# A change to a kernel

A Trainium2 kernel in raw Bass. Each change is traced through the code before it is run; then its result is given, and at the end why.

## The inputs

From the reference program:

~~~python
kernel_name = 'mk_vit_tower_d1_tok_img512_r4_0f24f9'
~~~

The reference program's inputs, by name, type and shape:

~~~text
x: float32 [64, 3, 196, 196]
L0_tok_W: float32 [128, 588]
L0_tok_b: float32 [128]
L0_tok_token: float32 [1, 128]
L0_tok_pos: float32 [197, 128]
L0_attn_Wk: float32 [128, 128]
L0_attn_bk: float32 [128]
L0_attn_Wv: float32 [128, 128]
L0_attn_bv: float32 [128]
L0_attn_Wq: float32 [128, 128]
L0_attn_bq: float32 [128]
L0_attn_Wo: float32 [128, 128]
L0_attn_bo: float32 [128]
L0_ffn_r_w1: float32 [128, 32]
L0_ffn_r_b1: float32 [32]
L0_ffn_r_w2: float32 [32, 3]
L0_ffn_r_b2: float32 [3]
L0_ffn_wq0: float32 [128, 128]
L0_ffn_wk0: float32 [128, 128]
L0_ffn_wv0: float32 [128, 128]
L0_ffn_wo0: float32 [128, 128]
L0_ffn_wq1: float32 [128, 128]
L0_ffn_wk1: float32 [128, 64]
L0_ffn_wv1: float32 [128, 64]
L0_ffn_wo1: float32 [128, 128]
L0_ffn_wq2: float32 [128, 128]
L0_ffn_wk2: float32 [128, 16]
L0_ffn_wv2: float32 [128, 16]
L0_ffn_wo2: float32 [128, 128]
~~~

## The kernel

This version passes the check below. Parts that the changes do not touch are left out, as marked.

~~~python
from contextlib import ExitStack
import concourse.bass as bass
from concourse import mybir
B, C, H, P, D = 64, 3, 196, 14, 128
N = H // P
S = N * N + 1
T = (S + 1) // 2
SP = 2 * T
IN = C * P * P
HEADS, DK = 8, 16
KV = (8, 4, 1)
ROWS = C * P
SHIFTS = 3
STEPS = (P + SHIFTS - 1) // SHIFTS
KROWS = SHIFTS * ROWS
LR, DECAY, EPS = 0.1, 0.9, 1e-05
RING = 16
BATCH = 4
SPLIT = 4
PAIRS = HEADS // 2
SIDE = SPLIT * DK
CHUNK = 2 * SP
# ... lines 23 to 25 left out
ALU = mybir.AluOpType
ACT = mybir.ActivationFunctionType
AX = mybir.AxisListType
class Image:
    def __init__(self, round_, ring):
        self.round, self.ring = round_, ring
    @property
    def i(self):
        return self.round * RING + self.ring
    def back(self, lag):
        return Image(self.round + (self.ring - lag) // RING, (self.ring - lag) % RING)
    def exists(self):
        return not isinstance(self.round, int) or 0 <= self.i < B
    def has(self, earlier):
        return not isinstance(self.round, int) or self.i >= earlier
    def use(self, places):
        return self.round * (RING // places) + self.ring // places + 1
def run_slots(slot, lag):
    for n in range(B + lag):
        slot(Image(n // RING, n % RING))
def two(ap):
    return ap.rearrange("p (t e) -> p t e", t=2)
def column(of):
    return of.rearrange("(d a) -> d a", a=1)
def keys(kt):
    return T if kt == 0 else S - T
SHIFTED, PATCHED, TURNED, ADDED, ROUTED = 2, 3, 4, 5, 9
PROJECTED, STACKED, MAXED, TOPPED, MIXING, ENDING, STORED = 10, 11, 12, 13, 14, 15, 16
IMGS, TURNS = 4, 8
def tower(nc, ins, out):
    with ExitStack() as ctx:
        sb = lambda name, shape, dt=F32: ctx.enter_context(nc.sbuf_tensor(name, shape, dt))
        sem = lambda name: ctx.enter_context(nc.semaphore(name))
        image = ins["x"]
        ident = sb("ident", [128, 128])
        w_rows, w_perm = sb("w_rows", [128, IN]), sb("w_perm", [128, STEPS, 128])
        w_tok = sb("w_tok", [128, STEPS, D])
        pos_rows, plus_rows, add_rows = sb("pos_rows", [T, 2, D]), sb("plus_rows", [T, 2, D]), sb("add_rows", [T, 2, D])
# ... lines 64 to 68 left out
        wo_attn, w_kq, w_vo = sb("wo_attn", [D, D]), sb("w_kq", [D, D]), sb("w_vo", [D, D])
# ... lines 70 to 76 left out
        raw = [[sb(f"raw{i}{k}", [D, D if k in "qo" else n * DK]) for k in ("qk" if n == HEADS else "qkv")]
               for i, n in enumerate(KV)]
        sets = sb("sets", [D, len(KV) * 4 * D])
        img = [sb(f"img{j}", [KROWS, N * H]) for j in range(IMGS)]
        cols = [sb(f"cols{j}", [KROWS, STEPS, SP]) for j in range(2)]
        h0 = sb("h0", [T, 2 * D])
        xhat1 = [sb(f"xhat1_{j}", [T, 2, D]) for j in range(2)]
        x1t, zt, ut = sb("x1t", [D, SP]), sb("zt", [D, SP]), sb("ut", [D, SP])
# ... lines 85 to 115 left out
        ps = ctx.enter_context(nc.psum_tensor("ps", [128, 8, 512], F32))
        M0, E0, MIX, CX, CY, CZ = 0, 2, 4, 5, 6, 7
        w_rows_in, tok_in, attn_in, ffn_in = sem("w_rows_in"), sem("tok_in"), sem("attn_in"), sem("ffn_in")
        pool_step, dve_step, pe_step, dve_inner = sem("pool_step"), sem("dve_step"), sem("pe_step"), sem("dve_inner")
        w_tok_ready, add_ready, mask_ready, w_kq_ready, w_vo_ready = (
            sem(x) for x in ("w_tok_ready", "add_ready", "mask_ready", "w_kq_ready", "w_vo_ready"))
        picks_set = sem("picks_set")
        img_padded, pads_ready, x_pads_ready, half_ready, cols_padded = (
            sem(x) for x in ("img_padded", "pads_ready", "x_pads_ready", "half_ready", "cols_padded"))
        picks_ready, halves_set, ones_set, sets_built, w1_ready = (
            sem(x) for x in ("picks_ready", "halves_set", "ones_set", "sets_built", "w1_ready"))
        img_in = [sem(f"img_in{j}") for j in range(IMGS)]
        img_shifted = [sem(f"img_shifted{j}") for j in range(IMGS)]
        cols_ready, patches_done, h0_ready, stats1_done, mv1_done = (
            sem(x) for x in ("cols_ready", "patches_done", "h0_ready", "stats1_done", "mv1_done"))
        var1_done, rstd1_done, scaled1_done, shift1_done, norm1_done, kept = (
            sem(x) for x in ("var1_done", "rstd1_done", "scaled1_done", "shift1_done", "norm1_done", "kept"))
        turned1, x1t_ready, z_done, z_ready, scores_done, att_ready = (
# ... lines 134 to 137 left out
        hid_done, hid_ready, log_done, log_ready, e_ready, chosen_ready, route_step = (
            sem(x) for x in ("hid_done", "hid_ready", "log_done", "log_ready", "e_ready", "chosen_ready", "route_step"))
# ... lines 140 to 144 left out
        qk_done, hi_ready, lo_ready = sem("qk_done"), sem("hi_ready"), sem("lo_ready")
        v_done, v_ready = sem("v_done"), sem("v_ready")
        m_done, m_read, split_hi, split_done = (sem(x) for x in ("m_done", "m_read", "split_hi", "split_done"))
        top_turned, top_ready = sem("top_turned"), sem("top_ready")
        e_done, exp_done, pv_done = sem("e_done"), sem("exp_done"), sem("pv_done")
        mix_ready, mix_rowed, rsum_done, mixed_ready = (sem(x) for x in ("mix_ready", "mix_rowed", "rsum_done", "mixed_ready"))
        mixed_turned, mixed_t_ready, fin_done, h2_ready = (sem(x) for x in ("mixed_turned", "mixed_t_ready", "fin_done", "h2_ready"))
        IMG_DMAS, SHIFT_DMAS, STACK_DMAS = 16 * C, 16 * (SHIFTS - 1), 16 * SPLIT
        block = ctx.enter_context(nc.Block())
        def batch_of(b):
            return b.round * (RING // BATCH) + b.ring // BATCH + 1
        @block.sync
        def _(sp):
            sp.dma_start(w_rows[:, :], ins["L0_tok_W"]).then_inc(w_rows_in, 16)
            sp.wait_ge(img_padded, IMGS)
            def shift(b):
                place = img[b.ring % IMGS]
                sp.wait_ge(img_in[b.ring % IMGS], IMG_DMAS * b.use(IMGS))
                for g in range(1, SHIFTS):
                    width = N * H - g * STEPS
                    sp.dma_start(place[g::SHIFTS, 0:width],
                                 place[0::SHIFTS, g * STEPS:N * H]).then_inc(img_shifted[b.ring % IMGS], 16)
            def stack_up(b):
                sp.wait_ge(lo_ready, b.i + 1)
                if b.has(4):
                    sp.wait_ge(e_done, 8 * b.i - 24)
                for s, (q_half, k_half) in enumerate(((0, 2), (0, 3), (1, 2), (1, 3))):
                    sp.dma_start(stack[b.ring % 4][s:2 * SIDE:SPLIT, :, :, :].bitcast(F32),
                                 qk[b.ring % 2][:, q_half:k_half + 1:k_half - q_half, :].bitcast(F32)
                                 ).then_inc(stacked[b.ring % 4], 16)
            def store(b):
                sp.wait_ge(h2_ready, b.i + 1)
                for t in range(2):
                    sp.dma_start(out[bass.ds(b.i, 1), t * T:t * T + keys(t), :].rearrange("a s e -> (a s) e"),
                                 h1[b.ring][0:keys(t), t, :]).then_inc(stored[b.ring], 16)
            def load(b):
                if b.has(IMGS):
                    sp.wait_ge(cols_ready, b.i - IMGS + 1)
                for c in range(C):
                    src = image[bass.ds(b.i, 1), c, :, :].rearrange("a (i p) w -> (a p) i w", p=P)
                    r0 = SHIFTS * P * c
                    sp.dma_start(img[b.ring % IMGS][r0:r0 + SHIFTS * P:SHIFTS, 0:N * H].rearrange("p (i w) -> p i w", w=H),
                                 src).then_inc(img_in[b.ring % IMGS], 16)
            def ffn_weights(i):
                set_of = sets[:, i * 4 * D:(i + 1) * 4 * D].rearrange("p (w e) -> p w e", w=4)
                sp.dma_start(raw[i][0][:, :], ins[f"L0_ffn_wq{i}"]).then_inc(ffn_in, 16)
                sp.dma_start(raw[i][1][:, :], ins[f"L0_ffn_wk{i}"]).then_inc(ffn_in, 16)
                v_to = set_of[:, 2, :] if KV[i] == HEADS else raw[i][2][:, :]
                sp.dma_start(v_to, ins[f"L0_ffn_wv{i}"]).then_inc(ffn_in, 16)
                sp.dma_start(set_of[:, 3, :], ins[f"L0_ffn_wo{i}"]).then_inc(ffn_in, 16)
            def routing_weights():
                for to, name in ((r_w1, "r_w1"), (r_w2, "r_w2")):
                    sp.dma_start(to[:, :], ins[f"L0_ffn_{name}"]).then_inc(ffn_in, 16)
                sp.dma_start(r_b1[:, :], column(ins["L0_ffn_r_b1"])).then_inc(ffn_in, 16)
                sp.dma_start(r_b2[:, :], ins["L0_ffn_r_b2"].rearrange("(a k) -> a k", a=1)).then_inc(ffn_in, 16)
            def slot(n):
                shifted = n.back(SHIFTED)
                if isinstance(n.round, int) and n.i == 1:
                    shifted = n.back(1)
                if isinstance(n.round, int) and n.i == SHIFTED:
                    shifted = Image(-1, 0)
                plan = [(shift, shifted), (stack_up, n.back(STACKED)), (store, n.back(STORED)),
                        (load, n)]
                for step, b in plan:
                    if b.exists():
                        step(b)
                if 2 <= n.i < 2 + len(KV):
                    ffn_weights(n.i - 2)
                if n.i == 2 + len(KV):
                    routing_weights()
            run_slots(slot, STORED)
            for j in range(RING):
                sp.wait_ge(stored[j], 32 * B // RING)
        @block.gpsimd
        def _(pool):
# ... lines 220 to 258 left out
            def weights_of(b):
                which = pool.value_load(choice[0:1, b.ring:b.ring + 1], min_val=0, max_val=len(KV) - 1)
                return pool.snap(which * 4 * D)
# ... lines 262 to 285 left out
            def spread2(b):
                pool.wait_ge(mv2_done, b.i + 1)
                nc.gpsimd.tensor_tensor(var2[:, :], mv2[:, :, 1], eps[:, :], ALU.add).then_inc(var2_done, 1)
                pool.wait_ge(var2_done, b.i + 1)
                if b.has(1):
                    pool.wait_ge(norm2_done, b.i)
                nc.gpsimd.tensor_tensor(rstd2[:, :], var2[:, :], half[:, :], ALU.pow).then_inc(rstd2_done, 1)
# ... lines 293 to 309 left out
            def keep_h0(b):
                pool.wait_ge(attn_in, 16 * 9)
                pool.wait_ge(h0_ready, b.i + 1)
                if b.has(RING):
                    pool.wait_ge(stored[b.ring], 32 * b.round)
                nc.gpsimd.tensor_tensor(h1[b.ring][:, :, :], two(h0[:, :]), bo_rows[:, :, :], ALU.add).then_inc(kept, 1)
            def slot(n):
                plan = [(copy_qk, n.back(PROJECTED)), (copy_v, n.back(TOPPED)), (spread2, n.back(ADDED)),
                        (normalise1, n.back(PATCHED)), (keep_h0, n.back(PATCHED))]
                for step, b in plan:
                    if b.exists():
                        step(b)
                if ROUTED - len(KV) <= n.i < ROUTED:
                    build_set(n.i - ROUTED + len(KV))
            run_slots(slot, TOPPED)
        @block.tensor
        def _(pe):
# ... lines 327 to 336 left out
            for t in range(2):
                last = nc.tensor.matmul(ps[0:T, CY, t * T:(t + 1) * T], power_wide[:, t, :], ident[0:T, 0:T],
                                        start=True, stop=True)
            last.then_inc(pe_step, 1)
            pe.wait_ge(dve_step, 3)
            nc.tensor.matmul(ps[:, CZ, 0:D], w_bias[1][:, :], w_bias[0][:, :], start=True, stop=True)
            nc.tensor.matmul(ps[:, CZ, D:2 * D], w_bias[2][:, :], wo_attn[:, :], start=True, stop=True).then_inc(pe_step, 1)
            pe.wait_ge(pads_ready, 1)
            pe.wait_ge(picks_ready, 1)
            pe.wait_ge(w_tok_ready, 1)
            def patches(b, t):
                if t == 0:
                    pe.wait_ge(cols_ready, b.i + 1)
                    if b.has(1):
                        pe.wait_ge(h0_ready, b.i)
                    last_qk = b.back(PROJECTED + 1 - PATCHED)
                    if last_qk.exists():
                        pe.wait_ge(lo_ready, last_qk.i + 1)
                for s in range(STEPS):
                    last = nc.tensor.matmul(ps[0:T, CX, t * D:(t + 1) * D],
                                            cols[b.ring % 2][:, s, t * T:(t + 1) * T], w_tok[0:KROWS, s, :],
                                            start=(s == 0), stop=(s == STEPS - 1))
                if t == 1:
                    last.then_inc(patches_done, 1)
            def turn_normed1(b):
                pe.wait_ge(norm1_done, b.i + 1)
                if b.has(1):
                    pe.wait_ge(u_ready, b.i)
                else:
                    pe.wait_ge(w_vo_ready, 1)
                for t in range(2):
                    last = nc.tensor.transpose(ps[:, CY, t * T:(t + 1) * T], xhat1[b.ring % 2][:, t, :], ident[0:T, 0:T])
                last.then_inc(turned1, 1)
            def project_z(b):
                pe.wait_ge(x1t_ready, b.i + 1)
                topped = b.back(TOPPED - TURNED)
                if topped.exists():
                    pe.wait_ge(top_ready, topped.i + 1)
                nc.tensor.matmul(ps[:, CY, 0:SP], w_kq[:, :], x1t[:, :], start=True, stop=True).then_inc(z_done, 1)
            def scores(b):
                pe.wait_ge(z_ready, b.i + 1)
                routing = b.back(ROUTED - TURNED)
                if routing.ring % BATCH == 0 and routing.exists():
                    pe.wait_ge(hid_ready, batch_of(routing))
                nc.tensor.matmul(ps[0:T, CY, 0:SP], zt[:, 0:T], x1t[:, :], start=True, stop=True)
                nc.tensor.matmul(ps[0:T, CY, SP:SP + T], zt[:, T:SP], x1t[:, T:SP],
                                 start=True, stop=True).then_inc(scores_done, 1)
            def weigh(b):
                pe.wait_ge(att_ready, b.i + 1)
                xhat = xhat1[b.ring % 2]
# ... lines 387 to 409 left out
            def route_hidden(b):
                pe.wait_ge(x2t_ready, b.i + BATCH)
                ended = b.back(ENDING - ROUTED)
                if ended.exists():
# ... lines 414 to 417 left out
                nc.tensor.matmul(ps[0:D // 4, MIX, 400:400 + BATCH], r_w1_mean[:, :], sums[:, b.ring % TURNS:b.ring % TURNS + BATCH],
                                 start=True, stop=True).then_inc(hid_done, 1)
            def route_logits(b):
                turned = b.back(TURNED - ROUTED)
                if not turned.exists():
                    pe.wait_ge(hid_ready, batch_of(b))
                for j in range(BATCH):
                    at = 400 + j * len(KV)
                    last = nc.tensor.matmul(ps[0:1, MIX, at:at + len(KV)], hidden[:, j:j + 1], r_w2[:, :],
                                            start=True, stop=True)
                last.then_inc(log_done, 1)
            def project_qk(b):
                pe.wait_ge(w_copied, b.i + 1)
                topped = b.back(TOPPED - PROJECTED)
                if topped.exists():
                    pe.wait_ge(v_ready, topped.i + 1)
                else:
                    pe.wait_ge(h0_ready, b.i + 1 + PROJECTED - PATCHED)
# ... lines 436 to 526 left out
            def turn_mixed(b):
                pe.wait_ge(mixed_ready, b.i + 1)
                for t in range(2):
                    last = nc.tensor.transpose(ps[:, CZ, SP + t * T:SP + (t + 1) * T], mixed[:, t, :], ident[0:T, 0:T])
                last.then_inc(mixed_turned, 1)
# ... lines 532 to 541 left out
            def slot(n):
                patched, turned, added = n.back(PATCHED), n.back(TURNED), n.back(ADDED)
                projected, maxed, topped = n.back(PROJECTED), n.back(MAXED), n.back(TOPPED)
                mixing, ending = n.back(MIXING), n.back(ENDING)
                routing = n.back(ROUTED) if n.back(ROUTED).ring % BATCH == 0 else Image(-1, 0)
                plan = [
                    (max_scores, maxed, 0), (key_scores, mixing, 0),
                    (attend_out, added), (turn_top, topped), (turn_normed1, turned), (patches, patched, 0),
                    (mix_values, ending, 1),
                    (max_scores, maxed, 1), (key_scores, mixing, 1),
                    (patches, patched, 1), (project_z, turned), (row_mix, ending), (route_hidden, routing),
                    (max_scores, maxed, 2), (key_scores, mixing, 2),
                    (scores, turned), (route_logits, routing), (project_v, topped), (turn_normed2, added),
                    (turn_mixed, ending), (mix_values, mixing, 0),
                    (max_scores, maxed, 3), (key_scores, mixing, 3),
                    (project_qk, projected), (weigh, turned), (project_out, ending),
                ]
                filling = [
                    (patches, patched, 0), (attend_out, added), (patches, patched, 1), (turn_normed1, turned),
                    (project_z, turned), (route_hidden, routing), (scores, turned), (route_logits, routing),
                    (project_qk, projected), (weigh, turned), (turn_normed2, added),
                ]
                for step, b, *which in filling if n.i < MAXED else plan:
                    if b.exists():
                        step(b, *which)
            run_slots(slot, ENDING)
        @block.vector
        def _(dve):
            for j in range(IMGS):
                nc.vector.memset(img[j][:, N * H - (SHIFTS - 1) * STEPS:], 0.0).then_inc(img_padded, 1)
            for j in range(2):
                nc.vector.memset(cols[j][:, :, 0:1], 0.0)
                nc.vector.memset(cols[j][:, :, S:SP], 0.0).then_inc(cols_padded, 1)
            nc.vector.memset(w_perm[:, :, :], 0.0).then_inc(dve_inner, 1)
            dve.wait_ge(dve_inner, 1)
            dve.wait_ge(w_rows_in, 16)
# ... lines 578 to 586 left out
            nc.vector.tensor_tensor(picks[:, 1, :], ident[:, SIDE + PAIRS:SIDE + HEADS],
                                    ident[:, SIDE + HEADS + PAIRS:SIDE + 2 * HEADS], ALU.add).then_inc(picks_set, 1)
            dve.wait_ge(picks_set, 1)
            nc.vector.tensor_tensor(picks[:, 0, :], picks[:, 0, :], picks[:, 1, :], ALU.add).then_inc(picks_set, 1)
            dve.wait_ge(picks_set, 2)
            nc.vector.tensor_copy(pick_rows[:, :, :], picks[:, 0, :].unsqueeze(2).to_broadcast([2 * SIDE, PAIRS, T])).then_inc(picks_ready, 1)
            nc.vector.memset(x1t[:, S:SP], 0.0)
            for j in range(TURNS):
                last = nc.vector.memset(x2t[j][:, S:SP], 0.0)
            last.then_inc(x_pads_ready, 1)
            nc.vector.memset(top_halves[:, :, :], 0.0).then_inc(halves_set, 1)
            for j in range(2):
                last = nc.vector.memset(v_ones[j][:, :, :, DK:], 1.0)
            last.then_inc(ones_set, 1)
            nc.vector.memset(add_rows[96:T, 1, :], 0.0).then_inc(dve_inner, 1)
            dve.wait_ge(tok_in, 16 * 5)
            dve.wait_ge(dve_inner, 2)
# ... lines 604 to 619 left out
            last.then_inc(dve_step, 1)
            dve.wait_ge(pe_step, 3)
            nc.vector.scalar_tensor_tensor(mask[:, 0:SP], ps[0:T, CY, 0:SP], powers[:, 2:3], causal[:, :], ALU.mult, ALU.mult)
            nc.vector.scalar_tensor_tensor(mask[:, SP:SP + T], ps[0:T, CY, 0:T], powers[:, 2:3], causal[:, 0:T],
                                           ALU.mult, ALU.mult).then_inc(mask_ready, 1)
            dve.wait_ge(mask_ready, 1)
            dve.wait_ge(add_ready, 1)
            dve.wait_ge(x_pads_ready, 1)
            dve.wait_ge(halves_set, 1)
            nc.vector.memset(w_shift[:, 0:1], 0.0).then_inc(pads_ready, 1)
            def tokens(b):
                dve.wait_ge(patches_done, b.i + 1)
                if b.has(1):
                    dve.wait_ge(kept, b.i)
                    dve.wait_ge(norm1_done, b.i)
                nc.vector.tensor_tensor(two(h0[:, :]), two(ps[0:T, CX, 0:2 * D]), add_rows[:, :, :],
                                        ALU.add).then_inc(h0_ready, 1)
                dve.wait_ge(h0_ready, b.i + 1)
                for t in range(2):
                    last = nc.vector.bn_stats(stats1[:, t, :], h0[:, t * D:(t + 1) * D])
                last.then_inc(stats1_done, 1)
                dve.wait_ge(add_ready, 1)
                dve.wait_ge(stats1_done, b.i + 1)
                for t in range(2):
                    last = nc.vector.bn_aggr(mv1[:, t, :], stats1[:, t, :])
                last.then_inc(mv1_done, 1)
                if isinstance(b.round, int) and b.i == 4:
                    dve.wait_ge(ffn_in, 16 * 16)
                    nc.vector.tensor_scalar(r_w1_mean[:, :], r_w1[:, :], 1.0 / S, None, ALU.mult).then_inc(w1_ready, 1)
            def mask_scores(b):
                dve.wait_ge(scores_done, b.i + 1)
                if b.has(1):
                    dve.wait_ge(u_done, b.i)
                nc.vector.tensor_tensor(att[:, :], ps[0:T, CY, 0:SP + T], mask[:, :], ALU.mult).then_inc(att_ready, 1)
            def add_attention(b):
                dve.wait_ge(out_done, b.i + 1)
                dve.wait_ge(kept, b.i + 1)
# ... lines 657 to 675 left out
            def route_relu(b):
                dve.wait_ge(hid_done, batch_of(b))
                if b.has(BATCH):
                    dve.wait_ge(log_done, batch_of(b) - 1)
                nc.vector.tensor_scalar(hidden[:, :], ps[0:D // 4, MIX, 400:400 + BATCH], r_b1[:, :], 0.0,
                                        ALU.add, ALU.max).then_inc(hid_ready, 1)
# ... lines 682 to 718 left out
            def low_halves(b):
                dve.wait_ge(hi_ready, b.i + 1)
                nc.vector.tensor_tensor(qk[b.ring % 2][:, 1::2, :], two(ps[:, CX, 0:2 * SP]),
                                        qk[b.ring % 2][:, 0::2, :].bitcast(F32), ALU.subtract).then_inc(lo_ready, 1)
# ... lines 723 to 742 left out
            def finish(b):
                dve.wait_ge(fin_done, b.i + 1)
                nc.vector.tensor_tensor(h1[b.ring][:, :, :], two(ps[0:T, CZ, 0:2 * D]), h1[b.ring][:, :, :], ALU.add).then_inc(h2_ready, 1)
            def slot(n):
                patched, turned, added = n.back(PATCHED), n.back(TURNED), n.back(ADDED)
                projected, maxed, ending = n.back(PROJECTED), n.back(MAXED), n.back(ENDING)
                routing = n.back(ROUTED) if n.back(ROUTED).ring % BATCH == 0 else Image(-1, 0)
                choosing = n.back(ROUTED + 1) if n.back(ROUTED + 1).ring % BATCH == 0 else Image(-1, 0)
                plan = [(choose, choosing), (maximum, maxed, 0), (maximum, maxed, 1), (add_attention, added),
                        (maximum, maxed, 2), (maximum, maxed, 3), (normalise2, added), (tokens, patched),
                        (normalise, ending), (route_relu, routing), (maximum, maxed, 4), (maximum, maxed, 5),
                        (route_bias, routing), (mask_scores, turned), (maximum, maxed, 6), (maximum, maxed, 7),
                        (split_top, maxed), (finish, ending), (low_halves, projected)]
                if n.i < MAXED:
                    plan = [(choose, choosing), (add_attention, added), (tokens, patched), (route_relu, routing),
                            (mask_scores, turned), (route_bias, routing), (normalise2, added), (low_halves, projected)]
                if n.i < MAXED:
                    plan = [(choose, choosing), (add_attention, added), (tokens, patched), (route_relu, routing),
                            (mask_scores, turned), (route_bias, routing), (normalise2, added), (low_halves, projected)]
                for step, b, *which in plan:
                    if b.exists():
                        step(b, *which)
            run_slots(slot, ENDING)
        @block.scalar
        def _(act):
# ... lines 768 to 775 left out
            act.dma_start(plus_rows[0:1, 0, :], ins["L0_tok_token"]).then_inc(tok_in, 16)
            act.dma_start(plus_rows[1:T, 0, :], ins["L0_tok_b"].partition_broadcast(T - 1)).then_inc(tok_in, 16)
            act.dma_start(plus_rows[0:S - T, 1, :], ins["L0_tok_b"].partition_broadcast(S - T)).then_inc(tok_in, 16)
            act.wait_ge(pe_step, 1)
            nc.scalar.activation(w_tok[:, :, :], ps[:, 0:STEPS, 0:D], ACT.Copy).then_inc(w_tok_ready, 1)
            act.wait_ge(cols_padded, 2)
            def patch_columns(b, part):
                if part == 0:
                    act.wait_ge(img_in[b.ring % IMGS], IMG_DMAS * b.use(IMGS))
                    act.wait_ge(img_shifted[b.ring % IMGS], SHIFT_DMAS * b.use(IMGS))
                    if b.has(2):
                        act.wait_ge(patches_done, b.i - 1)
                    if b.i == 1:
                        act.wait_ge(pe_step, 4)
                        nc.scalar.activation(w_kq[:, :], ps[:, CZ, 0:D], ACT.Copy)
                        nc.scalar.activation(w_vo[:, :], ps[:, CZ, D:2 * D], ACT.Copy).then_inc(w_vo_ready, 1)
                        act.wait_ge(x_pads_ready, 1)
                        act.wait_ge(ones_set, 1)
                first, end = ((0, 3), (3, STEPS))[part]
                last = nc.scalar.activation(cols[b.ring % 2][:, first:end, 1:S],
                                            img[b.ring % IMGS][:, :].rearrange("p (t w) -> p w t", w=P)[:, first:end, :],
                                            ACT.Copy)
                if part == 1:
                    last.then_inc(cols_ready, 1)
            def keep_x1t(b):
                act.wait_ge(turned1, b.i + 1)
                if b.has(1):
                    act.wait_ge(scores_done, b.i)
                nc.scalar.activation(x1t[:, 0:S], ps[:, CY, 0:S], ACT.Copy).then_inc(x1t_ready, 1)
            def keep_z(b):
                act.wait_ge(z_done, b.i + 1)
                if b.has(1):
                    act.wait_ge(scores_done, b.i)
                nc.scalar.activation(zt[:, :], ps[:, CY, 0:SP], ACT.Copy).then_inc(z_ready, 1)
            def keep_u(b):
                act.wait_ge(u_done, b.i + 1)
                if b.has(1):
                    act.wait_ge(out_done, b.i)
                nc.scalar.activation(ut[:, :], ps[:, CY, 0:SP], ACT.Copy).then_inc(u_ready, 1)
            def keep_x2t(b):
                act.wait_ge(turned2, b.i + 1)
                if b.has(TURNS):
                    act.wait_ge(v_done, b.i - TURNS + 1)
                nc.scalar.activation(x2t[b.ring % TURNS][:, 0:S], ps[:, CZ, 0:S], ACT.Copy,
                                     accum_out=sums[:, b.ring % TURNS:b.ring % TURNS + 1]).then_inc(x2t_ready, 1)
            def route_exp(b):
                act.wait_ge(less_done, batch_of(b))
                nc.scalar.activation(e[:, :, :], less[:, :, :], ACT.Exp).then_inc(e_ready, 1)
            def high_halves(b):
                act.wait_ge(qk_done, b.i + 1)
                if b.has(2):
                    act.wait_ge(stacked[(b.ring - 2) % 4], STACK_DMAS * b.back(2).use(4))
                nc.scalar.activation(qk[b.ring % 2][:, 0::2, :], two(ps[:, CX, 0:2 * SP]), ACT.Copy).then_inc(hi_ready, 1)
            def exponent(b, c):
                act.wait_ge(e_done, 8 * b.i + c + 1)
                if b.has(1):
                    act.wait_ge(pv_done, 2 * b.i - (1 if c < 4 else 0))
                nc.scalar.activation(prob[:, c, :], ps[0:T, E0 + c % 2, 0:CHUNK], ACT.Exp,
                                     scale=DK ** -0.5).then_inc(exp_done, 1)
            def top_row(b):
                act.wait_ge(top_turned, b.i + 1)
                if b.has(2):
                    act.wait_ge(e_done, 8 * b.i - 8)
                nc.scalar.activation(top_rows[b.ring % 2][:, :], ps[:, CY, SP:2 * SP], ACT.Copy).then_inc(top_ready, 1)
# ... lines 840 to 846 left out
            def keep_mix(b):
                act.wait_ge(pv_done, 2 * (b.i + 1))
                if b.has(1):
                    act.wait_ge(mix_rowed, b.i)
                nc.scalar.activation(mix[:, :, :].rearrange("p g s -> p (g s)"), ps[:, MIX, 0:2 * SP],
                                     ACT.Copy).then_inc(mix_ready, 1)
            def keep_mixed_t(b):
                act.wait_ge(mixed_turned, b.i + 1)
                if b.has(1):
                    act.wait_ge(fin_done, b.i)
                nc.scalar.activation(mixed_t[:, :], ps[:, CZ, SP:2 * SP], ACT.Copy).then_inc(mixed_t_ready, 1)
            def slot(n):
                shifted, turned, added = n.back(SHIFTED), n.back(TURNED), n.back(ADDED)
                projected, topped, mixing, ending = n.back(PROJECTED), n.back(TOPPED), n.back(MIXING), n.back(ENDING)
                routing = n.back(ROUTED) if n.back(ROUTED).ring % BATCH == 0 else Image(-1, 0)
                plan = [(exponent, mixing, 0), (exponent, mixing, 1), (keep_x1t, turned), (top_row, topped),
                        (keep_mix, ending),
                        (exponent, mixing, 2), (exponent, mixing, 3), (keep_z, turned), (patch_columns, shifted, 0),
                        (exponent, mixing, 4), (exponent, mixing, 5), (keep_v, topped), (keep_mixed_t, ending),
                        (keep_x2t, added),
                        (exponent, mixing, 6), (exponent, mixing, 7), (route_exp, routing), (high_halves, projected),
                        (keep_u, turned), (patch_columns, shifted, 1)]
                if n.i < MAXED:
                    plan = [(keep_x1t, turned), (keep_z, turned), (patch_columns, shifted, 0), (keep_x2t, added),
                            (route_exp, routing), (high_halves, projected), (patch_columns, shifted, 1), (keep_u, turned)]
                for step, b, *which in plan:
                    if b.exists():
                        step(b, *which)
            run_slots(slot, ENDING)
def build(nc, ins, out):
    tower(nc, ins, out)
INPUTS = ["x", "L0_tok_W", "L0_tok_b", "L0_tok_token", "L0_tok_pos",
# ... lines 879 to 883 left out
def kernel(**inputs):
# ... lines 885 to 889 left out
    for name in INPUTS:
        a = np.ascontiguousarray(inputs[name])
        arrays[f"in_{name}"] = a
        ins[name] = nc.dram_tensor(f"in_{name}", a.shape, mybir.dt.from_np(a.dtype), kind="ExternalInput").ap()
    out = nc.dram_tensor("out", (B, S, D), F32, kind="ExternalOutput").ap()
# ... lines 895 to 897 left out
~~~

## The check

Each version is built for the chip and then run in the instruction-level simulator with its race detector on. The run must end, and the outputs must be finite and agree with the reference within bounds. A version can fail by a data race, a semaphore race, a deadlock, NaN or inf, wrong values, a read of memory that it has not written, or a refusal by the build. The simulator fills memory that was never written with NaN and refuses most reads of bytes that still belong to an earlier tile. The race detector takes semaphore waits and drains, with what follows from them, as order. Queue order serves between TensorE's matmuls and transposes, except in the row-tile case below; on another engine it does not order a compute instruction's write after an earlier compute instruction's read, whatever the distance. It also counts as data races, when nothing orders them, two engines on one PSUM bank and 32-partition quadrant, reads included; two matmuls from different row tiles of one tiling mode into one bank and quadrant; and two Pool instructions in which different Q7 cores both read or both write the same 16 partitions, the cores being counted from each operand's start partition. A wait on an engine's compute instruction covers its earlier compute instructions. Most reads of SBUF or PSUM bytes last written under another tensor's name are refused, padding included.

## Change 1, to the kernel above

~~~diff
--- before.py
+++ after.py
@@ -13,6 +13,9 @@
 SHIFTS = 3
 STEPS = (P + SHIFTS - 1) // SHIFTS
 KROWS = SHIFTS * ROWS
+HALVES = 2
+LINES = N // HALVES
+SPOTS = LINES * N
 LR, DECAY, EPS = 0.1, 0.9, 1e-05
 RING = 16
 BATCH = 4
@@ -49,7 +52,7 @@
     return of.rearrange("(d a) -> d a", a=1)
 def keys(kt):
     return T if kt == 0 else S - T
-SHIFTED, PATCHED, TURNED, ADDED, ROUTED = 2, 3, 4, 5, 9
+PACKED, GATHERED, PATCHED, TURNED, ADDED, ROUTED = 1, 2, 3, 4, 5, 9
 PROJECTED, STACKED, MAXED, TOPPED, MIXING, ENDING, STORED = 10, 11, 12, 13, 14, 15, 16
 IMGS, TURNS = 4, 8
 def tower(nc, ins, out):
@@ -77,8 +80,10 @@
         raw = [[sb(f"raw{i}{k}", [D, D if k in "qo" else n * DK]) for k in ("qk" if n == HEADS else "qkv")]
                for i, n in enumerate(KV)]
         sets = sb("sets", [D, len(KV) * 4 * D])
-        img = [sb(f"img{j}", [KROWS, N * H]) for j in range(IMGS)]
-        cols = [sb(f"cols{j}", [KROWS, STEPS, SP]) for j in range(2)]
+        img = [sb(f"img{j}", [ROWS * HALVES, LINES * H]) for j in range(IMGS)]
+        packed = [sb(f"packed{j}", [ROWS * HALVES, P, SPOTS]) for j in range(2)]
+        cols = [sb(f"cols{j}", [KROWS, HALVES, STEPS, SPOTS]) for j in range(2)]
+        h0t = sb("h0t", [D, SP])
         h0 = sb("h0", [T, 2 * D])
         xhat1 = [sb(f"xhat1_{j}", [T, 2, D]) for j in range(2)]
         x1t, zt, ut = sb("x1t", [D, SP]), sb("zt", [D, SP]), sb("ut", [D, SP])
@@ -120,14 +125,15 @@
         w_tok_ready, add_ready, mask_ready, w_kq_ready, w_vo_ready = (
             sem(x) for x in ("w_tok_ready", "add_ready", "mask_ready", "w_kq_ready", "w_vo_ready"))
         picks_set = sem("picks_set")
-        img_padded, pads_ready, x_pads_ready, half_ready, cols_padded = (
-            sem(x) for x in ("img_padded", "pads_ready", "x_pads_ready", "half_ready", "cols_padded"))
+        img_padded, pads_ready, x_pads_ready, half_ready = (
+            sem(x) for x in ("img_padded", "pads_ready", "x_pads_ready", "half_ready"))
         picks_ready, halves_set, ones_set, sets_built, w1_ready = (
             sem(x) for x in ("picks_ready", "halves_set", "ones_set", "sets_built", "w1_ready"))
         img_in = [sem(f"img_in{j}") for j in range(IMGS)]
-        img_shifted = [sem(f"img_shifted{j}") for j in range(IMGS)]
-        cols_ready, patches_done, h0_ready, stats1_done, mv1_done = (
-            sem(x) for x in ("cols_ready", "patches_done", "h0_ready", "stats1_done", "mv1_done"))
+        gathered = [sem(f"gathered{j}") for j in range(2)]
+        packed_ready, patches_done, h0_ready, stats1_done, mv1_done = (
+            sem(x) for x in ("packed_ready", "patches_done", "h0_ready", "stats1_done", "mv1_done"))
+        h0t_ready, rows_done = sem("h0t_ready"), sem("rows_done")
         var1_done, rstd1_done, scaled1_done, shift1_done, norm1_done, kept = (
             sem(x) for x in ("var1_done", "rstd1_done", "scaled1_done", "shift1_done", "norm1_done", "kept"))
         turned1, x1t_ready, z_done, z_ready, scores_done, att_ready = (
@@ -149,21 +155,22 @@
         e_done, exp_done, pv_done = sem("e_done"), sem("exp_done"), sem("pv_done")
         mix_ready, mix_rowed, rsum_done, mixed_ready = (sem(x) for x in ("mix_ready", "mix_rowed", "rsum_done", "mixed_ready"))
         mixed_turned, mixed_t_ready, fin_done, h2_ready = (sem(x) for x in ("mixed_turned", "mixed_t_ready", "fin_done", "h2_ready"))
-        IMG_DMAS, SHIFT_DMAS, STACK_DMAS = 16 * C, 16 * (SHIFTS - 1), 16 * SPLIT
+        IMG_DMAS, GATHER_DMAS, STACK_DMAS = 16 * C, 16 * SHIFTS, 16 * SPLIT
         block = ctx.enter_context(nc.Block())
         def batch_of(b):
             return b.round * (RING // BATCH) + b.ring // BATCH + 1
         @block.sync
         def _(sp):
             sp.dma_start(w_rows[:, :], ins["L0_tok_W"]).then_inc(w_rows_in, 16)
-            sp.wait_ge(img_padded, IMGS)
-            def shift(b):
-                place = img[b.ring % IMGS]
-                sp.wait_ge(img_in[b.ring % IMGS], IMG_DMAS * b.use(IMGS))
-                for g in range(1, SHIFTS):
-                    width = N * H - g * STEPS
-                    sp.dma_start(place[g::SHIFTS, 0:width],
-                                 place[0::SHIFTS, g * STEPS:N * H]).then_inc(img_shifted[b.ring % IMGS], 16)
+            sp.wait_ge(img_padded, 2)
+            def gather(b):
+                sp.wait_ge(packed_ready, b.i + 1)
+                if b.has(2):
+                    sp.wait_ge(patches_done, b.i - 1)
+                for g in range(SHIFTS):
+                    steps = min(STEPS, P - g * STEPS)
+                    sp.dma_start(cols[b.ring % 2][g::SHIFTS, :, 0:steps, :],
+                                 packed[b.ring % 2][:, g * STEPS:g * STEPS + steps, :]).then_inc(gathered[b.ring % 2], 16)
             def stack_up(b):
                 sp.wait_ge(lo_ready, b.i + 1)
                 if b.has(4):
@@ -179,12 +186,10 @@
                                  h1[b.ring][0:keys(t), t, :]).then_inc(stored[b.ring], 16)
             def load(b):
                 if b.has(IMGS):
-                    sp.wait_ge(cols_ready, b.i - IMGS + 1)
+                    sp.wait_ge(packed_ready, b.i - IMGS + 1)
                 for c in range(C):
-                    src = image[bass.ds(b.i, 1), c, :, :].rearrange("a (i p) w -> (a p) i w", p=P)
-                    r0 = SHIFTS * P * c
-                    sp.dma_start(img[b.ring % IMGS][r0:r0 + SHIFTS * P:SHIFTS, 0:N * H].rearrange("p (i w) -> p i w", w=H),
-                                 src).then_inc(img_in[b.ring % IMGS], 16)
+                    sp.dma_start(img[b.ring % IMGS][c * P * HALVES:(c + 1) * P * HALVES, :],
+                                 image[b.i, c, :, :].rearrange("(i p) w -> p i w", p=P)).then_inc(img_in[b.ring % IMGS], 16)
             def ffn_weights(i):
                 set_of = sets[:, i * 4 * D:(i + 1) * 4 * D].rearrange("p (w e) -> p w e", w=4)
                 sp.dma_start(raw[i][0][:, :], ins[f"L0_ffn_wq{i}"]).then_inc(ffn_in, 16)
@@ -198,13 +203,7 @@
                 sp.dma_start(r_b1[:, :], column(ins["L0_ffn_r_b1"])).then_inc(ffn_in, 16)
                 sp.dma_start(r_b2[:, :], ins["L0_ffn_r_b2"].rearrange("(a k) -> a k", a=1)).then_inc(ffn_in, 16)
             def slot(n):
-                shifted = n.back(SHIFTED)
-                if isinstance(n.round, int) and n.i == 1:
-                    shifted = n.back(1)
-                if isinstance(n.round, int) and n.i == SHIFTED:
-                    shifted = Image(-1, 0)
-                plan = [(shift, shifted), (stack_up, n.back(STACKED)), (store, n.back(STORED)),
-                        (load, n)]
+                plan = [(gather, n.back(GATHERED)), (stack_up, n.back(STACKED)), (store, n.back(STORED)), (load, n)]
                 for step, b in plan:
                     if b.exists():
                         step(b)
@@ -344,20 +343,22 @@
             pe.wait_ge(pads_ready, 1)
             pe.wait_ge(picks_ready, 1)
             pe.wait_ge(w_tok_ready, 1)
-            def patches(b, t):
-                if t == 0:
-                    pe.wait_ge(cols_ready, b.i + 1)
-                    if b.has(1):
-                        pe.wait_ge(h0_ready, b.i)
-                    last_qk = b.back(PROJECTED + 1 - PATCHED)
-                    if last_qk.exists():
-                        pe.wait_ge(lo_ready, last_qk.i + 1)
+            def patches(b):
+                pe.wait_ge(gathered[b.ring % 2], GATHER_DMAS * b.use(2))
+                if b.has(1):
+                    pe.wait_ge(h0_ready, b.i)
+                last_qk = b.back(PROJECTED + 1 - PATCHED)
+                if last_qk.exists():
+                    pe.wait_ge(lo_ready, last_qk.i + 1)
                 for s in range(STEPS):
-                    last = nc.tensor.matmul(ps[0:T, CX, t * D:(t + 1) * D],
-                                            cols[b.ring % 2][:, s, t * T:(t + 1) * T], w_tok[0:KROWS, s, :],
+                    last = nc.tensor.matmul(ps[:, CX, 0:N * N], w_tok[0:KROWS, s, :], cols[b.ring % 2][:, :, s, :],
                                             start=(s == 0), stop=(s == STEPS - 1))
-                if t == 1:
-                    last.then_inc(patches_done, 1)
+                last.then_inc(patches_done, 1)
+            def turn_patches(b):
+                pe.wait_ge(h0t_ready, b.i + 1)
+                for t in range(2):
+                    last = nc.tensor.transpose(ps[0:T, CX, (2 + t) * D:(3 + t) * D], h0t[:, t * T:(t + 1) * T], ident[:, :])
+                last.then_inc(rows_done, 1)
             def turn_normed1(b):
                 pe.wait_ge(norm1_done, b.i + 1)
                 if b.has(1):
@@ -375,9 +376,6 @@
                 nc.tensor.matmul(ps[:, CY, 0:SP], w_kq[:, :], x1t[:, :], start=True, stop=True).then_inc(z_done, 1)
             def scores(b):
                 pe.wait_ge(z_ready, b.i + 1)
-                routing = b.back(ROUTED - TURNED)
-                if routing.ring % BATCH == 0 and routing.exists():
-                    pe.wait_ge(hid_ready, batch_of(routing))
                 nc.tensor.matmul(ps[0:T, CY, 0:SP], zt[:, 0:T], x1t[:, :], start=True, stop=True)
                 nc.tensor.matmul(ps[0:T, CY, SP:SP + T], zt[:, T:SP], x1t[:, T:SP],
                                  start=True, stop=True).then_inc(scores_done, 1)
@@ -418,9 +416,7 @@
                 nc.tensor.matmul(ps[0:D // 4, MIX, 400:400 + BATCH], r_w1_mean[:, :], sums[:, b.ring % TURNS:b.ring % TURNS + BATCH],
                                  start=True, stop=True).then_inc(hid_done, 1)
             def route_logits(b):
-                turned = b.back(TURNED - ROUTED)
-                if not turned.exists():
-                    pe.wait_ge(hid_ready, batch_of(b))
+                pe.wait_ge(hid_ready, batch_of(b))
                 for j in range(BATCH):
                     at = 400 + j * len(KV)
                     last = nc.tensor.matmul(ps[0:1, MIX, at:at + len(KV)], hidden[:, j:j + 1], r_w2[:, :],
@@ -546,18 +542,18 @@
                 routing = n.back(ROUTED) if n.back(ROUTED).ring % BATCH == 0 else Image(-1, 0)
                 plan = [
                     (max_scores, maxed, 0), (key_scores, mixing, 0),
-                    (attend_out, added), (turn_top, topped), (turn_normed1, turned), (patches, patched, 0),
-                    (mix_values, ending, 1),
+                    (turn_top, topped), (turn_normed1, turned), (attend_out, added), (patches, patched),
+                    (project_z, turned), (mix_values, ending, 1),
                     (max_scores, maxed, 1), (key_scores, mixing, 1),
-                    (patches, patched, 1), (project_z, turned), (row_mix, ending), (route_hidden, routing),
+                    (turn_patches, patched), (scores, turned), (row_mix, ending), (route_hidden, routing),
                     (max_scores, maxed, 2), (key_scores, mixing, 2),
-                    (scores, turned), (route_logits, routing), (project_v, topped), (turn_normed2, added),
-                    (turn_mixed, ending), (mix_values, mixing, 0),
+                    (turn_normed2, added), (project_v, topped), (route_logits, routing), (turn_mixed, ending),
+                    (weigh, turned), (mix_values, mixing, 0),
                     (max_scores, maxed, 3), (key_scores, mixing, 3),
-                    (project_qk, projected), (weigh, turned), (project_out, ending),
+                    (project_qk, projected), (project_out, ending),
                 ]
                 filling = [
-                    (patches, patched, 0), (attend_out, added), (patches, patched, 1), (turn_normed1, turned),
+                    (patches, patched), (turn_normed1, turned), (attend_out, added), (turn_patches, patched),
                     (project_z, turned), (route_hidden, routing), (scores, turned), (route_logits, routing),
                     (project_qk, projected), (weigh, turned), (turn_normed2, added),
                 ]
@@ -567,11 +563,8 @@
             run_slots(slot, ENDING)
         @block.vector
         def _(dve):
-            for j in range(IMGS):
-                nc.vector.memset(img[j][:, N * H - (SHIFTS - 1) * STEPS:], 0.0).then_inc(img_padded, 1)
             for j in range(2):
-                nc.vector.memset(cols[j][:, :, 0:1], 0.0)
-                nc.vector.memset(cols[j][:, :, S:SP], 0.0).then_inc(cols_padded, 1)
+                nc.vector.memset(cols[j][:, :, STEPS - 1, :], 0.0).then_inc(img_padded, 1)
             nc.vector.memset(w_perm[:, :, :], 0.0).then_inc(dve_inner, 1)
             dve.wait_ge(dve_inner, 1)
             dve.wait_ge(w_rows_in, 16)
@@ -590,6 +583,8 @@
             nc.vector.tensor_tensor(picks[:, 0, :], picks[:, 0, :], picks[:, 1, :], ALU.add).then_inc(picks_set, 1)
             dve.wait_ge(picks_set, 2)
             nc.vector.tensor_copy(pick_rows[:, :, :], picks[:, 0, :].unsqueeze(2).to_broadcast([2 * SIDE, PAIRS, T])).then_inc(picks_ready, 1)
+            nc.vector.memset(h0t[:, 0:1], 0.0)
+            nc.vector.memset(h0t[:, S:SP], 0.0)
             nc.vector.memset(x1t[:, S:SP], 0.0)
             for j in range(TURNS):
                 last = nc.vector.memset(x2t[j][:, S:SP], 0.0)
@@ -628,22 +623,22 @@
             dve.wait_ge(halves_set, 1)
             nc.vector.memset(w_shift[:, 0:1], 0.0).then_inc(pads_ready, 1)
             def tokens(b):
-                dve.wait_ge(patches_done, b.i + 1)
+                dve.wait_ge(rows_done, b.i + 1)
                 if b.has(1):
                     dve.wait_ge(kept, b.i)
                     dve.wait_ge(norm1_done, b.i)
-                nc.vector.tensor_tensor(two(h0[:, :]), two(ps[0:T, CX, 0:2 * D]), add_rows[:, :, :],
+                nc.vector.tensor_tensor(two(h0[:, :]), two(ps[0:T, CX, 2 * D:4 * D]), add_rows[:, :, :],
                                         ALU.add).then_inc(h0_ready, 1)
+            def measure(b):
                 dve.wait_ge(h0_ready, b.i + 1)
                 for t in range(2):
                     last = nc.vector.bn_stats(stats1[:, t, :], h0[:, t * D:(t + 1) * D])
                 last.then_inc(stats1_done, 1)
-                dve.wait_ge(add_ready, 1)
                 dve.wait_ge(stats1_done, b.i + 1)
                 for t in range(2):
                     last = nc.vector.bn_aggr(mv1[:, t, :], stats1[:, t, :])
                 last.then_inc(mv1_done, 1)
-                if isinstance(b.round, int) and b.i == 4:
+                if b.i == 4:
                     dve.wait_ge(ffn_in, 16 * 16)
                     nc.vector.tensor_scalar(r_w1_mean[:, :], r_w1[:, :], 1.0 / S, None, ALU.mult).then_inc(w1_ready, 1)
             def mask_scores(b):
@@ -749,15 +744,13 @@
                 routing = n.back(ROUTED) if n.back(ROUTED).ring % BATCH == 0 else Image(-1, 0)
                 choosing = n.back(ROUTED + 1) if n.back(ROUTED + 1).ring % BATCH == 0 else Image(-1, 0)
                 plan = [(choose, choosing), (maximum, maxed, 0), (maximum, maxed, 1), (add_attention, added),
-                        (maximum, maxed, 2), (maximum, maxed, 3), (normalise2, added), (tokens, patched),
-                        (normalise, ending), (route_relu, routing), (maximum, maxed, 4), (maximum, maxed, 5),
-                        (route_bias, routing), (mask_scores, turned), (maximum, maxed, 6), (maximum, maxed, 7),
+                        (maximum, maxed, 2), (maximum, maxed, 3), (tokens, patched), (normalise2, added),
+                        (normalise, ending), (route_relu, routing), (mask_scores, turned), (route_bias, routing),
+                        (maximum, maxed, 4), (maximum, maxed, 5), (measure, patched),
+                        (maximum, maxed, 6), (maximum, maxed, 7),
                         (split_top, maxed), (finish, ending), (low_halves, projected)]
                 if n.i < MAXED:
-                    plan = [(choose, choosing), (add_attention, added), (tokens, patched), (route_relu, routing),
-                            (mask_scores, turned), (route_bias, routing), (normalise2, added), (low_halves, projected)]
-                if n.i < MAXED:
-                    plan = [(choose, choosing), (add_attention, added), (tokens, patched), (route_relu, routing),
+                    plan = [(choose, choosing), (add_attention, added), (tokens, patched), (measure, patched), (route_relu, routing),
                             (mask_scores, turned), (route_bias, routing), (normalise2, added), (low_halves, projected)]
                 for step, b, *which in plan:
                     if b.exists():
@@ -776,27 +769,32 @@
             act.dma_start(plus_rows[0:1, 0, :], ins["L0_tok_token"]).then_inc(tok_in, 16)
             act.dma_start(plus_rows[1:T, 0, :], ins["L0_tok_b"].partition_broadcast(T - 1)).then_inc(tok_in, 16)
             act.dma_start(plus_rows[0:S - T, 1, :], ins["L0_tok_b"].partition_broadcast(S - T)).then_inc(tok_in, 16)
+            def pack(b, part):
+                if part == 0:
+                    act.wait_ge(img_in[b.ring % IMGS], IMG_DMAS * b.use(IMGS))
+                    if b.has(2):
+                        act.wait_ge(gathered[b.ring % 2], GATHER_DMAS * b.back(2).use(2))
+                first, end = ((0, P // 2), (P // 2, P))[part]
+                last = nc.scalar.activation(packed[b.ring % 2][:, first:end, :],
+                                            img[b.ring % IMGS][:, :].rearrange("p (x w) -> p w x", w=P)[:, first:end, :],
+                                            ACT.Copy)
+                if part == 1:
+                    last.then_inc(packed_ready, 1)
+            first_image = Image(0, 0)
+            pack(first_image, 0)
+            pack(first_image, 1)
             act.wait_ge(pe_step, 1)
             nc.scalar.activation(w_tok[:, :, :], ps[:, 0:STEPS, 0:D], ACT.Copy).then_inc(w_tok_ready, 1)
-            act.wait_ge(cols_padded, 2)
-            def patch_columns(b, part):
-                if part == 0:
-                    act.wait_ge(img_in[b.ring % IMGS], IMG_DMAS * b.use(IMGS))
-                    act.wait_ge(img_shifted[b.ring % IMGS], SHIFT_DMAS * b.use(IMGS))
-                    if b.has(2):
-                        act.wait_ge(patches_done, b.i - 1)
-                    if b.i == 1:
-                        act.wait_ge(pe_step, 4)
-                        nc.scalar.activation(w_kq[:, :], ps[:, CZ, 0:D], ACT.Copy)
-                        nc.scalar.activation(w_vo[:, :], ps[:, CZ, D:2 * D], ACT.Copy).then_inc(w_vo_ready, 1)
-                        act.wait_ge(x_pads_ready, 1)
-                        act.wait_ge(ones_set, 1)
-                first, end = ((0, 3), (3, STEPS))[part]
-                last = nc.scalar.activation(cols[b.ring % 2][:, first:end, 1:S],
-                                            img[b.ring % IMGS][:, :].rearrange("p (t w) -> p w t", w=P)[:, first:end, :],
-                                            ACT.Copy)
-                if part == 1:
-                    last.then_inc(cols_ready, 1)
+            act.wait_ge(pe_step, 4)
+            nc.scalar.activation(w_kq[:, :], ps[:, CZ, 0:D], ACT.Copy)
+            nc.scalar.activation(w_vo[:, :], ps[:, CZ, D:2 * D], ACT.Copy).then_inc(w_vo_ready, 1)
+            act.wait_ge(x_pads_ready, 1)
+            act.wait_ge(ones_set, 1)
+            def keep_h0t(b):
+                act.wait_ge(patches_done, b.i + 1)
+                if b.has(1):
+                    act.wait_ge(rows_done, b.i)
+                nc.scalar.activation(h0t[:, 1:S], ps[:, CX, 0:N * N], ACT.Copy).then_inc(h0t_ready, 1)
             def keep_x1t(b):
                 act.wait_ge(turned1, b.i + 1)
                 if b.has(1):
@@ -856,19 +854,20 @@
                     act.wait_ge(fin_done, b.i)
                 nc.scalar.activation(mixed_t[:, :], ps[:, CZ, SP:2 * SP], ACT.Copy).then_inc(mixed_t_ready, 1)
             def slot(n):
-                shifted, turned, added = n.back(SHIFTED), n.back(TURNED), n.back(ADDED)
+                turned, added, patched = n.back(TURNED), n.back(ADDED), n.back(PATCHED)
+                arrived = n.back(PACKED) if n.i > PACKED else Image(-1, 0)
                 projected, topped, mixing, ending = n.back(PROJECTED), n.back(TOPPED), n.back(MIXING), n.back(ENDING)
                 routing = n.back(ROUTED) if n.back(ROUTED).ring % BATCH == 0 else Image(-1, 0)
                 plan = [(exponent, mixing, 0), (exponent, mixing, 1), (keep_x1t, turned), (top_row, topped),
-                        (keep_mix, ending),
-                        (exponent, mixing, 2), (exponent, mixing, 3), (keep_z, turned), (patch_columns, shifted, 0),
+                        (keep_h0t, patched), (keep_z, turned), (keep_mix, ending),
+                        (exponent, mixing, 2), (exponent, mixing, 3), (pack, arrived, 0),
                         (exponent, mixing, 4), (exponent, mixing, 5), (keep_v, topped), (keep_mixed_t, ending),
-                        (keep_x2t, added),
-                        (exponent, mixing, 6), (exponent, mixing, 7), (route_exp, routing), (high_halves, projected),
-                        (keep_u, turned), (patch_columns, shifted, 1)]
+                        (keep_u, turned), (keep_x2t, added), (pack, arrived, 1),
+                        (exponent, mixing, 6), (exponent, mixing, 7), (route_exp, routing), (high_halves, projected)]
                 if n.i < MAXED:
-                    plan = [(keep_x1t, turned), (keep_z, turned), (patch_columns, shifted, 0), (keep_x2t, added),
-                            (route_exp, routing), (high_halves, projected), (patch_columns, shifted, 1), (keep_u, turned)]
+                    plan = [(keep_h0t, patched), (keep_x1t, turned), (keep_z, turned), (pack, arrived, 0),
+                            (route_exp, routing), (high_halves, projected), (pack, arrived, 1), (keep_u, turned),
+                            (keep_x2t, added)]
                 for step, b, *which in plan:
                     if b.exists():
                         step(b, *which)
~~~

### Trace

1. Hunks in order.
- Constants: `HALVES`=2, `LINES`=7, `SPOTS`=98.
- Slots: `PACKED`=1 and `GATHERED`=2 replace `SHIFTED`; `PATCHED` stays 3.
- Buffers: `img` [84,1372]x4, `packed` [84,14,98]x2, `cols` [126,2,5,98]x2, `h0t` [128,198].
- Semaphores: `gathered`, `packed_ready`, `h0t_ready`, `rows_done` arrive; `img_shifted`, `cols_ready`, `cols_padded` go.
- SP: `gather` replaces `shift`; `load` is rewritten.
- PE: `patches` yields transposed tokens in CX 0:196, and `turn_patches` writes CX 256:512. The `hid_ready` wait moves from `scores` to `route_logits`; the plans are reordered.
- DVE: memsets change, `tokens` splits into `tokens` and `measure`, and the plan is reordered.
- ACT: `pack` and `keep_h0t` replace `patch_columns`; the weight copies move to the preamble; `keep_u` now precedes `keep_x2t`.

2. Does the load put pixels where `pack` expects them? The source order is p, i, w (14,14,196). The destination is [28,1372] per channel, so pixel (p,i,w) lands on partition 28c+2p+i//7, column (i%7)*196+w. Three DMAs fill all 84 partitions. `pack` reads "p (x w) -> p w x" with w=14, x=98, giving packed[2r+half, pixel, line*14+col]. Every byte read has been loaded.

3. `gather` pairs cols[g::3,:,0:steps,:], 42x2xstepsx98, with packed[84,steps,98]. Flat order maps packed partition 2r+half to cols row 3r+g, that half. The printed `stack_up` already pairs a 4-D destination with a 3-D source. Partitions move through dim 0 on both SBUF sides, as the Trainium skill's SBUF page requires. Rows 3r+g match the old layout with pixel 5g+s. For g=2, steps=4, and step 4 keeps the zeros of `memset(cols[j][:, :, STEPS - 1, :], 0.0)`. SP waits `img_padded` 2 before any gather, which closes both the unwritten read and the write order.

4. Counts. gather(0) raises `gathered[0]` to 48, and patches(0) waits 48*use(2)=48. Image 17 has round 1, ring 1: use = 8+0+1 = 9, its ninth turn. Image 63: 24+7+1 = 32. gather(b) waits `patches_done` b-1, so gather(b-2) has landed before its semaphore is raised again. pack(b) waits for gather(b-2) before overwriting `packed`. load(b) waits `packed_ready` b-3, covering image b-4. The full multiples of 48 meet the DMA page's completion rule.

5. First and last trips. The ACT preamble packs image 0; `n.i > PACKED` skips slot 1, and slot 2 packs image 1. SP slot 2 gathers image 0, and PE slot 3 runs patches(0). Slot 64 packs image 63, slot 65 gathers it, slot 66 patches it. No image is packed twice or missed.

6. Is the matmul legal and right? Stationary w_tok[0:126,s,:] is [126,128], moving [126,2,98] has 196 columns, and the output [128,196] occupies 784 bytes of bank 5. Spot half*98+line*14+col is token-1, matching h0t[:,1:197]. The output is 2-D against a 3-D moving operand with equal counts; no printed line refuses that. Transposes [128,99] to [99,128] fit CX 256:512, and `tokens` reads there. Pad columns 0 and 197 of `h0t` are cleared before `pads_ready`, which PE awaits.

7. Bank CX. patches(b) waits `h0_ready` b, which implies `rows_done` and `h0t_ready` of the previous image, and waits `lo_ready` for the previous slot's qk. `turn_patches` waits `h0t_ready`, so ACT has finished reading. Can `project_qk` meet the `tokens` read? Through slot 12 it waits `h0_ready` explicitly: at n=12, 2+1+7=10 covers image 9. Later, `weigh` precedes it and needs `att_ready`; `mask_scores` follows `tokens` on DVE. `project_v` is hidden; its own waits cannot be read.

8. `h0t` reuse: `keep_h0t` waits `rows_done` b.i. `h0` reuse: `tokens` still waits `kept` and `norm1_done`. Those also protect `stats1` and `mv1` in the later `measure`. The dropped `add_ready` wait stands in the DVE preamble.

9. Is MIX still guarded? Without the `scores` wait, `route_logits` waits `hid_ready` unconditionally before overwriting column 400. Between it and `route_hidden`, the printed plan has no `mix_values`. The guard has moved with its use.

10. Bank CY. `turn_top` now precedes `attend_out`. Might the previous `keep_u` still be reading CY? `turn_normed1` waits `u_ready` but comes after. From slot 15, `key_scores` of part 0 presumably needs an exponent issued after `keep_u`; slots 13 and 14 have no such earlier exponent. `turn_top` is left out, so this remains open. `top_row` is safe: ACT waits `turned1` first, and `project_z` waits `top_ready`.

11. ACT places `keep_x2t` after `keep_u`, so `u_ready` no longer covers its read of CZ. In filling slots from 6, `attend_out` may write CZ; its bank and waits are left out. This too is unresolved and no fault is shown.

12. Deadlock in a full slot. PE patches, then project_z, precede key_scores 1; ACT has exponents 0,1, `keep_x1t`, `top_row`, `keep_h0t`, `keep_z`, `keep_mix`, then 2,3. `keep_mix` needs mix_values(ending,1), also before key_scores 1. DVE maxima 2,3 need max_scores 1, which precedes `turn_patches`; `tokens` follows. Then `mask_scores` needs scores, and `route_bias` needs route_logits, before max_scores 3. `weigh` needs mask_scores; `keep_u` follows `keep_mixed_t` on ACT as `weigh` follows turn_mixed on PE. `measure` precedes the next `turn_normed1`. No cycle appears.

13. Preamble. ACT waits `img_in[0]`, whose load needs only the DVE's first memsets. It then signals `w_tok_ready` before waiting `pe_step` 4, which PE raises before waiting `w_tok_ready`. `x_pads_ready` and `ones_set` come from early DVE lines. `w_vo_ready` is raised before turn_normed1(0). No cycle is visible, though PE lines 327-336 are hidden.

14. Space: `img` falls 21952 bytes per partition and `cols` 80; `packed` adds 10976 and `h0t` 792. The total shrinks.

15. Weighing: layout, counts, new reuse and order close on printed lines. The open risks are the implicit CY and CZ guards in steps 10 and 11, both possible data races in early slots, and then the matmul operand shape. The riskiest new access is the transposed `h0t` round trip through CX, closed by `pe.wait_ge(h0t_ready, b.i + 1)` and `dve.wait_ge(rows_done, b.i + 1)`. The forecast is a pass, with a data race the main alternative.

Verdict before the run: it passes the check (chance of passing: 62 in 100).

### Result

The version passed the check. It also gave the right result on a Trainium2 chip.

## Why change 1 passed

A near version failed with a data race:

~~~text
PsumBankConflict: PSUM bank conflict (core 0): Activation READ(ps) and the earlier PE WRITE(ps) both use PSUM bank 6, partitions 0-31, and nothing orders them: the earlier instruction is PE instruction #223 and engine Activation is only synchronized with PE instructions through #219.
Prior Instruction I-6195 :  PE Matmult out=[dt.float32@ps_set+3369:[[4096, 128], [1, 99]]] in=[dt.float32@ident_set:[[128, 99], [1, 99]], dt.float32@top_halves_set+128:[[256, 99], [1, 128]]] start_tensor_calc=True stop_tensor_calc=True is_transpose=True tile_size=(128, 128) tile_position=(0, 0)  update:S[top_turned]++1
[cut]
~~~

From that version to this one:

~~~diff
--- before.py
+++ after.py
@@ -543,5 +543,5 @@
                 plan = [
                     (max_scores, maxed, 0), (key_scores, mixing, 0),
-                    (turn_normed1, turned), (attend_out, added), (turn_top, topped), (patches, patched),
+                    (turn_top, topped), (turn_normed1, turned), (attend_out, added), (patches, patched),
                     (project_z, turned), (mix_values, ending, 1),
                     (max_scores, maxed, 1), (key_scores, mixing, 1),
~~~

The near version broke at bank 6, `CY`. `turn_top` writes it, and ACT's `keep_x1t` reads it with `ps[:, CY, 0:S]`. Its only wait on this slot's PE work is `act.wait_ge(turned1, b.i + 1)`; its `scores_done` wait covers only the previous image.

Here the full plan runs `(turn_top, topped), (turn_normed1, turned), (attend_out, added)`. The `turned1` increment sits on a later PE instruction than `turn_top`, and by the check's rule a wait on an engine's compute instruction covers its earlier compute instructions. `top_row` comes next on ACT, with its own `top_turned` wait.

The near version put `turn_top` after `turn_normed1` and `attend_out`. Its message shows the PE write at 3369 = 6*512 + 297, that is column `SP + T` of bank 6, with `update:S[top_turned]++1`. Activation was synchronized only through #219, and the write is #223. The reading instruction is cut; it is likely `keep_x1t`, since `top_row` waits `top_turned`.

The columns are disjoint, but the check's rule, shared by the PSUM skill page, goes by bank and 32-partition quadrant, reads included. The kernel before the change also ran `turn_top` before `turn_normed1`, so the same wait protected it. In this version `turn_normed1` writes `CY` after `turn_top`, and ACT waits `turned1` before it reads; `project_z` then waits `top_ready` before its own write to `CY`.

The trace in hindsight. The forecast was right. Step 10 came nearest: "ACT waits `turned1` first, and `project_z` waits `top_ready`" holds the needed order. But it is used only for `top_row`; the read that matters, `keep_x1t` against `turn_top`'s write, is not named. Step 15 listed the CY and CZ guards as open, but called the `h0t` round trip through CX the riskiest new access. The simulator pass leaves no race found for the open doubts of steps 10 and 11 (the previous `keep_u` read of CY, the `keep_x2t` read of CZ) and accepts step 6's operand shapes; the chip run gave right values. Steps 7, 10, 11 and 13 touched left-out lines; step 10's key_scores order was presumed, and step 11's `attend_out` bank was a guess.

To carry over. When PE steps sharing a PSUM bank and 32-partition quadrant are reordered, check each other engine's read there, even of other columns: each PE write there must either be covered by a wait that the reading engine has passed before that read, or itself come after a wait that covers that read.
